# A change to a kernel

A Trainium2 kernel in Tile. Each change is traced through the code before it is run; then its result is given, and at the end why.

## The inputs

From the reference program:

~~~python
kernel_name = 'mk_conv_preact_d2_conv_nchw8_5b6c1f'
def setup_inputs(seed: int = 0):
    np.random.seed(seed)
    _w = jnp.asarray
    def _rec_inputs():
        import jax
        import jax.numpy as jnp
        _gk = jax.random.key(seed)
        x = 0.4999 + 0.2886 * jax.random.normal(jax.random.fold_in(_gk, 1), (32, 8, 256, 256), jnp.float32)
        return x
    x = _rec_inputs()
    def _L0_conv_setup():
        import jax, jax.numpy as jnp
        import numpy as np
        B, C_IN, C_OUT, HID, H, W = (32, 8, 8, 128, 256, 256)
        R, EPS, BETA, STEPS = (3.9, 0.3, 0.15, 15)
        GATE_HID = 8
        def _conv(x, w, b=None, groups=1):
            kh, kw = (w.shape[-2], w.shape[-1])
            y = jax.lax.conv_general_dilated(x, w, window_strides=(1, 1), padding=[(kh // 2, kh // 2), (kw // 2, kw // 2)], dimension_numbers=('NCHW', 'OIHW', 'NCHW'), feature_group_count=groups)
            if b is not None:
                y = y + b[None, :, None, None]
            return y
        key = jax.random.key(seed)
        ks = jax.random.split(key, 10)
        x = jax.random.uniform(ks[0], (B, C_IN, H, W), dtype=jnp.float32)
        K_raw = jnp.abs(jax.random.uniform(ks[1], (C_OUT, 1, 3, 3), dtype=jnp.float32))
        K_local = K_raw / K_raw.sum(axis=(-1, -2), keepdims=True)
        s = 0.05
        Wp = jax.random.normal(ks[2], (HID, C_IN, 3, 3), dtype=jnp.float32) * s
        bp = jax.random.normal(ks[3], (HID,), dtype=jnp.float32) * s
        Wu = jax.random.normal(ks[4], (C_OUT, HID, 1, 1), dtype=jnp.float32) * s
        bu = jax.random.normal(ks[5], (C_OUT,), dtype=jnp.float32) * s
        gate_in = C_IN + 2 * C_OUT
        Wg1 = jax.random.normal(ks[6], (GATE_HID, gate_in, 3, 3), dtype=jnp.float32) * s
        bg1 = jax.random.normal(ks[7], (GATE_HID,), dtype=jnp.float32) * s
        Wg2 = jax.random.normal(ks[8], (C_OUT, GATE_HID, 1, 1), dtype=jnp.float32) * s
        bg2 = jax.random.normal(ks[9], (C_OUT,), dtype=jnp.float32) * s
        return dict(x=x, K_local=K_local, Wp=Wp, bp=bp, Wu=Wu, bu=bu, Wg1=Wg1, bg1=bg1, Wg2=Wg2, bg2=bg2)
    _L0_conv_all = _L0_conv_setup()
    _L0_conv_in = {k: v for k, v in _L0_conv_all.items() if k in ('K_local', 'Wp', 'bp', 'Wu', 'bu', 'Wg1', 'bg1', 'Wg2', 'bg2', )}
    del _L0_conv_all
    def _L1_conv_setup():
        import jax
        import jax.numpy as jnp
        from jax import lax
        import numpy as np
        MAX_Q = 127.0
        def _quantize(v, scale):
            return jnp.clip(jnp.round(v * scale), -MAX_Q, MAX_Q)
        key = jax.random.key(seed)
        kx, kw, kb = jax.random.split(key, 3)
        x = jax.random.normal(kx, (32, 8, 384, 384), dtype=jnp.float32)
        weight = jax.random.normal(kw, (8, 8, 3, 3), dtype=jnp.float32) * 0.1
        bias = jax.random.normal(kb, (8,), dtype=jnp.float32) * 0.01
        return {'x': x, 'weight': weight, 'bias': bias}
    _L1_conv_all = _L1_conv_setup()
    _L1_conv_in = {k: v for k, v in _L1_conv_all.items() if k in ('weight', 'bias', )}
    del _L1_conv_all
    return {
        "x": x,
        "L0_conv_K_local": _L0_conv_in["K_local"],
        "L0_conv_Wp": _L0_conv_in["Wp"],
        "L0_conv_bp": _L0_conv_in["bp"],
        "L0_conv_Wu": _L0_conv_in["Wu"],
        "L0_conv_bu": _L0_conv_in["bu"],
        "L0_conv_Wg1": _L0_conv_in["Wg1"],
        "L0_conv_bg1": _L0_conv_in["bg1"],
        "L0_conv_Wg2": _L0_conv_in["Wg2"],
        "L0_conv_bg2": _L0_conv_in["bg2"],
        "L1_conv_weight": _L1_conv_in["weight"],
        "L1_conv_bias": _L1_conv_in["bias"],
    }
~~~

## The kernel

This version passes the check below. Parts that the changes do not touch are left out, as marked.

~~~python
from contextlib import ExitStack
import numpy as np
import concourse.bass as bass
import concourse.tile as tile
from concourse import mybir
from concourse._compat import with_exitstack
F32 = mybir.dt.float32
BF16 = mybir.dt.bfloat16
F32R = mybir.dt.float32r
AF = mybir.ActivationFunctionType
ALU = mybir.AluOpType
AX = mybir.AxisListType
DRAM = bass.MemoryType.DRAM
PSUM = bass.MemoryType.PSUM
P = 128
C = 8
H = W = 256
HID = 128
R_CML, EPS_CML, BETA, STEPS = 3.9, 0.3, 0.15, 15
GN_EPS = 1e-5
MAX_Q = 127.0
ROUND = 1.5 * 2.0**23
NB = 19
STEP = 14
PW = W + 2
PROWS = 268
ROW = 2 * C * PW
R4 = 32
NT = 9
TSTEP = 28
NJ = W // 4
GB = 4
NBUF = 3 * GB
FLOOR = -1.0e12
K_M, K_A, K_B, K_MASK, K_JUNK, K_GRP = 0, 384, 512, 640, 644, 646
K_COLS = 650
def _constants():
# ... lines 38 to 42 left out
    same = (c[:, None] // 2) == (c[None, :] // 2)
# ... lines 44 to 54 left out
    for g in range(4):
        k[:, K_GRP + g] = c // 2 == g
    return k
def _patches(kl):
    q, r = np.arange(P) // R4, 2 * (np.arange(P) % 16) + np.arange(P) // 16 % 2
    dq, ky = q[:, None] - q[None, :], r[:, None] - r[None, :] + 1
    upper = (q >= 2)[:, None] & np.ones((P, P), bool)
    kxs = [dq + 2, dq, np.where(upper, dq - 2, dq + 4)]
    out, centre = np.zeros((P, kl.shape[0], 3, P), np.float32), np.zeros((P, 3, P), np.float32)
    for i, kx in enumerate(kxs):
        ok = (kx >= 0) & (kx <= 2) & (ky >= 0) & (ky <= 2)
        for c in range(kl.shape[0]):
            out[:, c, i, :] = np.where(ok, kl[c][ky.clip(0, 2), kx.clip(0, 2)], 0.0)
        centre[:, i, :] = (kx == 1) & (ky == 1)
    return out, centre
@with_exitstack
def kernel_body(
# ... lines 72 to 85 left out
):
    nc = tc.nc
    B = x.shape[0]
    V, S, G, T = nc.vector, nc.scalar, nc.gpsimd, nc.tensor
    def dram_ap(t, offset, dims):
        return bass.AP(t.tensor, t.offset + offset, dims)
    cp = ctx.enter_context(tc.tile_pool(name="const", bufs=1))
    dp = ctx.enter_context(tc.tile_pool(name="scratch", bufs=1, space=DRAM))
    masks = cp.tile([P, 4], F32, name="masks")
    sel_a = cp.tile([P, P], F32, name="sel_a")
    sel_b = cp.tile([P, P], F32, name="sel_b")
    avg = cp.tile([P, P], F32, name="avg")
    mhalf = cp.tile([P, 4], F32, name="mhalf")
    lw = cp.tile([P, C, 3, P], F32, name="lw")
    junk = cp.tile([P, 2], F32, name="junk")
    grp = cp.tile([P, 4], F32, name="grp")
    mean_x = cp.tile([P, B, 4], F32, name="mean_x")
    rstd_x = cp.tile([P, B, 4], F32, name="rstd_x")
    gw = cp.tile([P, 9, P], F32, name="gw")
    gw2 = cp.tile([P, P], F32, name="gw2")
    qw = cp.tile([P, 3, P], BF16, name="qw")
    wp_hi = cp.tile([P, 3, HID], F32R, name="wp_hi")
    wp_lo = cp.tile([P, 3, HID], F32R, name="wp_lo")
    wu_z = cp.tile([HID, 56], F32, name="wu_z")
    bp_sb = cp.tile([P, 1], F32, name="bp_sb")
    bv = cp.tile([P, 4], F32, name="bv")
    sw = cp.tile([P, 1], F32, name="sw")
    mean_y = cp.tile([P, B], F32, name="mean_y")
    rstd_y = cp.tile([P, B], F32, name="rstd_y")
    dev_y = cp.tile([P, B], F32, name="dev_y")
    zt = cp.tile([P, 64], F32, name="zt")
    xp_s = [dp.tile([PROWS, 2, C, PW], F32, name=f"xp_s{i}") for i in range(NBUF)]
    xq_s = [dp.tile([C, H, 4, NJ], F32, name=f"xq_s{i}") for i in range(NBUF)]
    cm_s = [dp.tile([PROWS, C, W], F32, name=f"cm_s{i}") for i in range(NBUF)]
    nc_s = [dp.tile([PROWS, C, W], F32, name=f"nc_s{i}") for i in range(NBUF)]
    y_s = [dp.tile([PROWS, C, W], F32, name=f"y_s{b}") for b in range(B)]
    with tc.tile_pool(name="prep", bufs=1) as pp, tc.tile_pool(name="prep2", bufs=2) as pp2:
        kt = pp.tile([P, K_COLS], F32, name="kt")
        nc.sync.dma_start(kt, konst)
        nc.sync.dma_start(lw, kloc)
        kc = pp.tile([P, 3, P], F32, name="kc")
        nc.sync.dma_start(kc, kcen)
        g1 = pp.tile([P, 216], F32, name="g1")
        nc.sync.dma_start(g1, wg1)
        g2 = pp.tile([P, C], F32, name="g2")
        nc.sync.dma_start(g2, wg2)
        wl = pp.tile([P, 72], F32, name="wl")
        nc.sync.dma_start(wl, w1)
        wp32 = pp.tile([P, 3, HID], F32, name="wp32")
# ... lines 135 to 146 left out
        ):
            k = 64 if w == W else 43
            for row, m in ((0, 1), (257, 5), (262, 5), (267, 1)):
                borders.append(
                    (
                        dram_ap(t, row * n * w, [[w, m * n], [k, w // k], [1, k]]),
                        zt[: m * n, :k].unsqueeze(1).to_broadcast([m * n, w // k, k]),
                    )
                )
        for _ in range(4 * GB):
            nc.scalar.dma_start(*borders.pop(0))
        V.tensor_copy(masks, kt[:, K_MASK : K_MASK + 4])
        V.tensor_copy(junk, kt[:, K_JUNK : K_JUNK + 2])
        V.tensor_copy(grp, kt[:, K_GRP : K_GRP + 4])
        V.tensor_copy(sel_a, kt[:, K_A : K_A + P])
# ... lines 162 to 164 left out
        lin = -R_CML * (1.0 - BETA)
        V.tensor_scalar(kc, kc, lin * (1.0 - EPS_CML), None, ALU.mult)
        for c in range(C):
            V.scalar_tensor_tensor(lw[:, c], lw[:, c], lin * EPS_CML, kc, ALU.mult, ALU.add)
        def blocks(dst, src, off):
            for dy in range(3):
                t = kt[:, K_M + dy * P : K_M + (dy + 1) * P].rearrange("p (r o) -> p r o", o=C)
                w = src[:, off(dy) : off(dy) + C].unsqueeze(1).to_broadcast([P, 16, C])
                if dy == 0:
                    V.tensor_tensor(dst.rearrange("p (r o) -> p r o", o=C), t, w, ALU.mult)
                else:
                    tmp = pp2.tile([P, P], F32, name="tmp", tag="tmp")
                    V.tensor_tensor(tmp.rearrange("p (r o) -> p r o", o=C), t, w, ALU.mult)
                    V.tensor_tensor(dst, dst, tmp, ALU.add)
        for s in range(3):
            for dx in range(3):
                blocks(gw[:, s * 3 + dx, :], g1, lambda dy: ((s * 3 + dy) * 3 + dx) * C)
        V.tensor_tensor(
            gw2.rearrange("p (r o) -> p r o", o=C),
            kt[:, K_M + P : K_M + 2 * P].rearrange("p (r o) -> p r o", o=C),
            g2.unsqueeze(1).to_broadcast([P, 16, C]),
            ALU.mult,
        )
        wmax = pp.tile([P, 1], F32, name="wmax")
        V.tensor_reduce(wmax, wl, AX.X, ALU.max, apply_absolute_value=True)
        wall = pp.tile([P, 1], F32, name="wall")
        G.partition_all_reduce(wall, wmax, P, bass.bass_isa.ReduceOp.max)
        V.reciprocal(sw, wall)
        V.tensor_scalar(sw, sw, MAX_Q, None, ALU.mult)
        V.tensor_scalar(wl, wl, sw, None, ALU.mult)
        V.tensor_scalar(wl, wl, ROUND, ROUND, ALU.add, ALU.subtract)
        V.tensor_scalar(wl, wl, MAX_Q, -MAX_Q, ALU.min, ALU.max)
        for dx in range(3):
            t32 = pp2.tile([P, P], F32, name="t32", tag="t32")
            blocks(t32, wl, lambda dy: (dy * 3 + dx) * C)
            V.tensor_copy(qw[:, dx, :], t32)
    with ExitStack() as one:
        one.enter_context(tc.manual_schedule(engines={mybir.EngineType.PE}))
        pool = lambda name, bufs, **kw: one.enter_context(
            tc.tile_pool(name=name, bufs=bufs, reuse_waits="tile", **kw)
        )
        hp, xp, sp2, gp, bp2 = pool("hp", 12), pool("xp", 4), pool("sp2", 1), pool("gp", 3), pool("bp2", 2)
        st, imp, wk, wk1, np_ = pool("st", 2), pool("imp", 3), pool("wk", 2), pool("wk1", 2), pool("np", 1)
        ps_c, ps_a = pool("ps_c", 6, space=PSUM), pool("ps_a", 2, space=PSUM)
        fixed = lambda shape, name, dt=F32: np_.tile(shape, dt, name=name)
        hi, lo = fixed([P, 2, 2, PW], "hi", F32R), fixed([P, 2, 2, PW], "lo", F32R)
# ... lines 211 to 219 left out
        TU = 2 * NT
        m_a = [fixed([P, TU, NJ + 2], f"m_a{i}") for i in range(2)]
        m_b = [fixed([P, TU, NJ + 1], f"m_b{i}") for i in range(2)]
        d_a = [fixed([P, TU, NJ], f"d_a{i}") for i in range(4)]
        d_b = [fixed([P, TU, NJ + 1], f"d_b{i}") for i in range(4)]
        for t in m_a:
            G.memset(t[:, :, 0], 0.0)
            G.memset(t[:, :, NJ + 1], 0.0)
        for t in d_b:
            G.memset(t[:, :, 0], 0.0)
            G.memset(t[:, :, NJ], 0.0)
        def normalise(jobs):
            def begin(b, gs):
                xrs = []
                for g in gs:
                    xr = xp.tile([P, 2, 2, W], F32, name="xr", tag="xr")
                    nc.sync.dma_start(
                        xr.rearrange("p c h w -> p (c h) w"),
                        dram_ap(x, (b * C + 2 * g) * H * W, [[W, P], [P * W, 4], [1, W]]),
                    )
                    xrs.append(xr)
                return b, gs, xrs
            def take(b, gs, xrs):
                mv = st.tile([P, 2, 2], F32, name="mv", tag="mv")
                stats = st.tile([P, 2, 2, 6], F32, name="stats", tag="stats")
                for i, xr in enumerate(xrs):
                    for j in range(2):
                        V.bn_stats(stats[:, i, j, :], xr[:, j].rearrange("p h w -> p (h w)"))
                    V.bn_aggr(mv[:, i, :], stats[:, i].rearrange("p j s -> p (j s)"))
                return b, gs, xrs, mv
            def scale(b, gs, xrs, mv):
                n = len(gs)
                m = mean_x[:, b, gs[0] : gs[0] + n]
                pm = ps_c.tile([P, 512], F32, name="pm", tag="pt")
                T.matmul(pm[:, 0:n], avg, mv[:, :n, 0], start=True, stop=True)
                V.tensor_copy(m, pm[:, 0:n])
                e = st.tile([P, 2], F32, name="e", tag="e")[:, :n]
                V.tensor_tensor(e, mv[:, :n, 0], m, ALU.subtract)
                V.tensor_tensor(e, e, e, ALU.mult)
                V.tensor_tensor(e, e, mv[:, :n, 1], ALU.add)
                return e
            def stores(b, g, xq):
                for h in range(2):
# ... lines 263 to 266 left out
                for h in range(2):
                    for j, src in enumerate((hi, lo)):
                        nc.sync.dma_start(
                            dram_ap(
# ... lines 271 to 273 left out
                            ),
                            src.bitcast(F32)[:, :, h, :],
                        )
                ready.add((b, g))
            def end(b, gs, xrs, e):
                n = len(gs)
                pv = ps_c.tile([P, 512], F32, name="pv", tag="pt")
                T.matmul(pv[:, 0:n], avg, e, start=True, stop=True)
                rstd = rstd_x[:, b, gs[0] : gs[0] + n]
                V.tensor_scalar(rstd, pv[:, 0:n], GN_EPS, None, ALU.add)
                G.tensor_tensor(rstd, rstd, mhalf[:, 0:n], ALU.pow)
                for g, xr in zip(gs, xrs):
                    flat = xr.rearrange("p c h w -> p (c h w)")
                    V.tensor_scalar(
                        flat, flat, mean_x[:, b, g : g + 1], rstd_x[:, b, g : g + 1],
                        ALU.subtract, ALU.mult,
                    )
                    xq = sp2.tile([P, 2, 2, 4, NJ], F32, name="xq", tag="xq")
                    S.activation(
                        xq.rearrange("p c h q j -> p (c h) q j"),
                        xr.rearrange("p c h (j q) -> p (c h) q j", q=4),
                        AF.Copy,
                    )
                    inner = lambda t: t[:, :, :, 1 : 1 + W]
                    V.tensor_copy(inner(hi), xr)
                    G.tensor_tensor(inner(lo), xr, inner(hi).bitcast(F32), ALU.subtract)
                    yield 0.5
                    stores(b, g, xq)
                    yield 0.5
            ahead = None
            for job in [*jobs, None]:
                now = begin(*job) if job else None
                yield 0.5
                if ahead:
                    e = scale(*ahead)
                    yield 1.0
                    yield from end(*ahead[:3], e)
                ahead = take(*now) if job else None
                yield 0.5
        NG = B // GB
        ready = set()
        def lattice(g):
            def load(u):
                c, out, dmas = u % C, [], []
                assert all((u // C * GB + i, c // 2) in ready for i in range(GB))
                for s in range(2):
                    i = (2 * u + s) % 4
                    da, db = d_a[i], d_b[i]
                    for k in range(2):
                        src = xq_s[((u // C) * GB + 2 * s + k) % NBUF]
                        ts = slice(NT * k, NT * k + NT)
                        for i in range(8):
                            q, odd = divmod(i, 2)
                            dims = [[2 * W, 16], [TSTEP * W, NT], [1, NJ]]
                            dmas.append(
                                (
                                    da[16 * i : 16 * i + 16, ts, :],
                                    dram_ap(src, (c * H + odd) * W + q * NJ, dims),
                                )
                            )
                    dmas.append((db[R4:, :, 0:NJ], da[: P - R4, :, :]))
                    dmas.append((db[:R4, :, 1 : 1 + NJ], da[P - R4 :, :, :]))
                    out.append((da, db))
                return out, dmas
            def begin(ds, ts):
                (da, _), (_, db) = ds
                V.scalar_tensor_tensor(
                    m_a[0][:, ts, 1 : 1 + NJ], da[:, ts, :], 1.0, da[:, ts, :], ALU.subtract, ALU.mult
                )
                V.scalar_tensor_tensor(m_b[1][:, ts, :], db[:, ts, :], 1.0, db[:, ts, :], ALU.subtract, ALU.mult)
                for t in (*ds[0], *ds[1]):
                    S.activation(t[:, ts, :], t[:, ts, :], AF.Copy, scale=BETA)
            def store(b, c, fmt, t, k):
                dmas = []
                for q in range(4):
                    o = 1 if fmt == "b" and q == 0 else 0
                    phase = (q if fmt == "a" else (q + 3) % 4) * NJ
                    for odd in range(2):
                        part = R4 * q + 16 * odd
                        dst = dram_ap(
                            cm_s[b % NBUF],
                            ((3 + odd) * C + c) * W + phase,
                            [[2 * C * W, 14], [TSTEP * C * W, NT], [1, NJ]],
                        )
                        dmas.append((dst, t[part + 1 : part + 15, NT * k : NT * k + NT, o : o + NJ]))
                qs = ((0, 4, 0, 0),) if fmt == "a" else ((0, 1, 3, 1), (1, 4, 0, 0))
                for i, row, tile_ in ((0, 0, 0), (15, H - 2, NT - 1)):
                    for q0, q1, phase, o in qs:
                        dst = dram_ap(
                            cm_s[b % NBUF],
                            ((1 + row) * C + c) * W + phase * NJ,
                            [[NJ, q1 - q0], [C * W, 2], [1, NJ]],
                        )
                        dmas.append(
                            (dst, t[R4 * q0 + i : R4 * q1 : 16, NT * k + tile_, o : o + NJ])
                        )
                return dmas
            def background(n):
                for _ in range(min(n, len(later))):
                    nc.sync.dma_start(*later.pop(0))
                    n -= 1
                    issued[0] += 1
                if g == 0 and units.keys() - {0}:
                    for _ in range(min(n, len(borders))):
                        nc.sync.dma_start(*borders.pop(0))
            def exchange(t, k):
                above, below = slice(NT * k, NT * k + NT - 1), slice(NT * k + 1, NT * k + NT)
                nc.sync.dma_start(t[0::16, below, :], t[14::16, above, :])
                nc.sync.dma_start(t[15::16, above, :], t[1::16, below, :])
            tiles = [slice(6 * i, 6 * i + 6) for i in range(3)]
            if g == 0:
                units[0], dmas = load(0)
                for d in dmas:
                    nc.sync.dma_start(*d)
                for ts in tiles:
                    begin(units[0], ts)
            for c in range(C):
                u = g * C + c
                ds = units[u]
                for step in range(STEPS):
                    if step == 7 and u + 1 < NG * C:
                        units[u + 1], dmas = load(u + 1)
                        later.extend(dmas)
                    if step == STEPS - 1:
                        background(len(later))
                    for i, ts in enumerate(tiles):
                        jobs = []
                        for s in range(2):
                            a2b = (step + s) % 2 == 0
                            n = NJ + 1 if a2b else NJ
                            pt = ps_c.tile([P, 512], F32, name="pt", tag="pt")
                            jobs.append((s, a2b, n, pt[:, : 6 * n].rearrange("p (t j) -> p t j", j=n)))
                        for part in range(3):
                            for s, a2b, n, pt in jobs:
                                own = m_a[s][:, ts, 1 : 2 + NJ] if a2b else m_b[s][:, ts, 0:NJ]
                                beside = m_a[s][:, ts, 0 : 1 + NJ] if a2b else m_b[s][:, ts, 1 : 1 + NJ]
                                low = a2b == (part != 1)
                                half = slice(0, 64) if low else slice(64, P)
                                k = 2 if part == 2 else 0 if a2b else 1
                                T.matmul(
                                    pt[half], lw[:, c, k, half], beside if part == 2 else own,
                                    start=part < 2, stop=part > 0,
                                )
                        for s, a2b, n, pt in jobs:
                            gt = gp.tile([P, 6 * (NJ + 1)], F32, name="gt", tag="gt")
                            gt = gt[:, : 6 * n].rearrange("p (t j) -> p t j", j=n)
                            d = ds[s][1 if a2b else 0]
                            V.scalar_tensor_tensor(gt, pt, FLOOR, d[:, ts, :], ALU.max, ALU.add)
                            if step == STEPS - 1:
                                V.tensor_scalar(d[:, ts, :], gt, 0.0001, 1.0 - 0.0001, ALU.max, ALU.min)
                                continue
                            to = m_b[s][:, ts, :] if a2b else m_a[s][:, ts, 1 : 1 + NJ]
                            V.scalar_tensor_tensor(to, gt, 1.0, gt, ALU.subtract, ALU.mult)
                            if a2b:
                                edge = m_b[s][:, ts, 0 : NJ + 1 : NJ]
                                G.tensor_tensor(
                                    edge, edge, junk.unsqueeze(1).to_broadcast([P, 6, 2]), ALU.mult
                                )
                        for s, a2b, n, pt in jobs:
                            for k in range(2):
                                if i != k + 1:
                                    continue
                                if step == STEPS - 1:
                                    b = g * GB + 2 * s + k
                                    later.extend(store(b, c, "b" if a2b else "a", ds[s][1 if a2b else 0], k))
                                elif not a2b:
                                    exchange(m_a[s], k)
                        if step == STEPS - 1 and u + 1 in units:
                            begin(units[u + 1], ts)
                        background(3)
                    yield 5.91
            stored[g] = issued[0] + len(later)
            if g == NG - 1:
                background(len(later))
        ROWS = ((2, 4, 10, 12, 3, 5, 11, 13), (1, 6, 8, 14, 7, 9))
        FIRST, LAST = (2, 4, 10, 12), (1, 7, 9, 14)
        RUNS = (
            (((2, 4, 0),), ((10, 4, 0),)),
            (((6, 2, 0), (1, 1, 2)), ((8, 2, 0), (14, 1, 2))),
        )
        def rows(b, p, part):
            im = imp.tile([P, 2, 4, PW], F32R, name="im", tag="im")
            if p == 9:
                for q in range(2):
                    nc.sync.dma_start(
                        im.bitcast(F32)[64 * q : 64 * q + 48, 0, :2, :],
                        dram_ap(xp_s[b % NBUF], (252 + 2 * q) * ROW, [[PW, 48], [ROW, 2], [1, PW]]),
                    )
                return im
            for q, runs in enumerate(RUNS[part]):
                for first, n, at in runs:
                    for k in range(2):
                        nc.sync.dma_start(
                            im.bitcast(F32)[64 * q : 64 * q + 48, k, at : at + n, :],
                            dram_ap(
                                xp_s[b % NBUF],
                                (28 * p + STEP * k + first - 1) * ROW,
                                [[PW, 48], [ROW, n], [1, PW]],
                            ),
                        )
            return im
        loaded = {}
        def nca(b):
            def hidden(pair):
                phs = [ps_c.tile([P, 512], F32, name="ph", tag="pt") for _ in pair]
                n = pair[0].shape[1] * W
                for dx in range(3):
                    for w in (wp_hi, wp_lo):
                        for i, (ph, rhs) in enumerate(zip(phs, pair)):
                            T.matmul(
                                ph[:, :n].rearrange("p (h w) -> p h w", w=W),
                                w[64 * i : 64 * i + 48, dx, :],
                                rhs[:, :, dx : dx + W],
                                start=(dx == 0 and w is wp_hi),
                                stop=(dx == 2 and w is wp_lo),
                            )
                hs = []
                for ph in phs:
                    h = hp.tile([P, 512], F32, name="h", tag="h")
                    S.activation(h[:, :n], ph[:, :n], AF.Relu, bias=bp_sb)
                    hs.append(h)
                return hs
            def place(acc, rr, h, cols, first, last):
                g, i = rr // 4, rr % 4
                T.matmul(
                    acc[32 * g : 32 * g + 32, :cols], wu_z[:, 24 - 8 * i : 56 - 8 * i], h,
                    start=first, stop=last,
                )
            def products(acc, part, hs):
                for rr in ROWS[part]:
                    place(acc, rr, hs[rr], 512, rr in FIRST, rr in LAST)
            pend = done = None
            def drain():
                acc, p, part, hs = pend
                products(acc, part, hs)
                if part == 1:
                    o = wk.tile([P, 2, W], F32, name="nca", tag="nca", bufs=3)
                    S.activation(
                        o, acc.rearrange("p (k w) -> p k w", w=W), AF.Sigmoid, bias=bv[:, 2:3]
                    )
                    return (
                        dram_ap(
                            nc_s[b % NBUF],
# ... lines 517 to 522 left out
            for p in range(9):
                for part in range(2):
                    im = ahead
                    ahead = rows(b, p + part, 1 - part)
                    hs = {}
                    for i in range(4 - part):
                        two = hidden([im[64 * q : 64 * q + 48, :, i, :] for q in range(2)])
                        for q, runs in enumerate(RUNS[part]):
                            first, n, at = runs[0] if i < runs[0][1] else runs[1]
                            hs[first + i - at] = two[q]
                        if i == 1 and pend:
                            if done:
# ... lines 535 to 537 left out
                            yield 4.8
                        elif i == 1 or i == 3 - part:
                            yield 1.4 * (i % 2 + 1)
                    if part == 0:
                        acc = ps_a.tile([P, 512], F32, name="acc", tag="acc")
                    pend = (acc, p, part, hs)
            im = ahead
            if all((b + 1, g) in ready for g in range(4)):
# ... lines 546 to 552 left out
            acc = ps_a.tile([P, 512], F32, name="acc", tag="acc")
# ... lines 554 to 556 left out
            o = wk.tile([P, 2, W], F32, name="nca", tag="nca", bufs=3)
# ... lines 558 to 560 left out
        def scales(b):
            sc = st.tile([P, 4], F32, name="sc", tag="sc")
            pick = st.tile([P, 4], F32, name="pick", tag="pick")
            for i, t in enumerate((mean_x, rstd_x)):
                V.tensor_tensor(pick, t[:, b, :], grp, ALU.mult)
                V.tensor_reduce(sc[:, i : i + 1], pick, AX.X, ALU.add)
            for i in range(2):
                V.tensor_tensor(sc[:, 2 + i : 3 + i], sc[:, 0:1], masks[:, 2 + i : 3 + i], ALU.mult)
            return sc
        def stage(b, p, sc):
            k0, n = 2 * p, (2 if p < 9 else 1)
            xnb, cmb, nb = xnbs[p % 2], cmbs[(10 * b + p) % 3], nbs[(10 * b + p) % 3]
            nc.sync.dma_start(
# ... lines 574 to 576 left out
            cq = bp2.tile([P, 2, W], F32, name="cq", tag="cq")
# ... lines 578 to 581 left out
            xb = bp2.tile([P, 2, W], F32, name="xb", tag="xb", bufs=3)
            if p in (0, 9):
                G.memset(xb, 0.0)
            for k in range(n):
                r0, r1_ = (1 if k0 + k == 0 else 0), (16 if k0 + k < NB - 1 else 5)
                nc.sync.dma_start(
                    xb[r0 * C : r1_ * C, k, :],
# ... lines 589 to 593 left out
                )
            return xnb, xb, cmb, nb, cq, k0, n, sc
        def arrange(xnb, xb, cmb, nb, cq, k0, n, sc):
            for k in range(n):
# ... lines 598 to 601 left out
            for k in range(n):
                i = 2 if k0 + k == 0 else 3 if k0 + k == NB - 1 else 0
                V.tensor_scalar(
                    xnb[:, k, 1 : 1 + W], xb[:, k, :], sc[:, i : i + 1], sc[:, 1:2],
                    ALU.subtract, ALU.mult,
                )
            d = wk1.tile([P, 2, W], F32, name="d", tag="d")
            nin = nb[:, :n, 1 : 1 + W]
            G.tensor_tensor(d[:, :n, :], cmb[:, :n, 1 : 1 + W], nin, ALU.subtract)
            G.tensor_tensor(xb[:, :n, :], xb[:, :n, :], nin, ALU.add)
            return xnb, cmb, nb, d, xb
        staged = {}
        def begin_gate(b):
            sc = scales(b)
            return sc, stage(b, 0, sc)
        def gate(b):
            st_a = st.tile([P, 9, 6], F32, name="st_a", tag="st_a")
            st_b = st.tile([P, 6], F32, name="st_b", tag="st_b")
            mx = st.tile([P, 10], F32, name="mx", tag="mx")
            mn = st.tile([P, 10], F32, name="mn", tag="mn")
            def finish(p, r1, d, f):
                k0, n = 2 * p, (2 if p < 9 else 1)
                cols = n * W
                three = lambda t: t[:, :cols].rearrange("p (k w) -> p k w", w=W)
                pg = ps_c.tile([P, 512], F32, name="pg", tag="pt")
                for half in (slice(0, 64), slice(64, P)):
                    T.matmul(pg[half, :cols], gw2[:, half], r1[:, :cols], start=True, stop=True)
                gt = wk.tile([P, 512], F32, name="gate", tag="gate", bufs=3)
                S.activation(gt[:, :cols], pg[:, :cols], AF.Sigmoid, bias=bv[:, 1:2])
                y = gt
                V.tensor_tensor(three(y), three(gt), d[:, :n, :], ALU.mult)
                V.tensor_tensor(three(y), three(y), f[:, :n, :], ALU.add)
                rows = STEP if p < 9 else 4
                to_store = (
                    dram_ap(
# ... lines 637 to 639 left out
                )
                V.bn_stats(st_a[:, p, :] if p < 9 else st_b, y[:, :cols])
                V.tensor_reduce(mx[:, p : p + 1], y[:, :cols], AX.X, ALU.max)
                V.tensor_reduce(mn[:, p : p + 1], y[:, :cols], AX.X, ALU.min)
                return to_store
            last = done = None
            if b not in staged:
                staged[b] = begin_gate(b)
                yield 2.0
                staged[b] = staged[b][0], arrange(*staged[b][1])
            sc, ahead = staged.pop(b)
            for p in range(10):
                n = 2 if p < 9 else 1
                xnb, cmb, nb, d, f = ahead
                pa = ps_a.tile([P, 512], F32, name="pa", tag="acc")
                three = pa[:, : n * W].rearrange("p (k w) -> p k w", w=W)
                i = 0
                for s, t in ((0, xnb), (1, cmb), (2, nb)):
                    if s == 2 and p < 9:
                        ahead = arrange(*ahead)
                    elif s == 2 and b + 1 in staged:
                        staged[b + 1] = staged[b + 1][0], arrange(*staged[b + 1][1])
                    for dx in range(3):
                        for half in (slice(0, 64), slice(64, P)):
                            T.matmul(
                                three[half], gw[:, s * 3 + dx, half], t[:, :n, dx : dx + W],
                                start=(i == 0), stop=(i == 8),
                            )
# ... lines 668 to 672 left out
                    if s == 0 and p < 9:
                        ahead = stage(b, p + 1, sc)
                    elif s == 0 and (b + 1) % GB:
                        staged[b + 1] = begin_gate(b + 1)
                    if s == 1 and sums:
                        sums.pop(0)()
                    if s == 2:
                        r1 = wk.tile([P, 512], F32, name="r1", tag="r1")
                        S.activation(r1[:, : n * W], pa[:, : n * W], AF.Relu, bias=bv[:, 0:1])
                        last = (p, r1, d, f)
                    yield 3.5 if s == 0 and p else 2.6
            if done:
                nc.sync.dma_start(*done)
# ... lines 686 to 688 left out
            ma = st.tile([P, 2], F32, name="ma", tag="ma")
            mb = st.tile([P, 2], F32, name="mb", tag="mb")
            e = st.tile([P, 2], F32, name="e2", tag="e2")
            m, rstd = mean_y[:, b : b + 1], rstd_y[:, b : b + 1]
            def total(a, c):
                pm = ps_c.tile([P, 512], F32, name="pm", tag="pt")
                T.matmul(pm[:, 0:1], sel_a, a, start=True, stop=False)
                T.matmul(pm[:, 0:1], sel_b, c, start=False, stop=True)
                return pm[:, 0:1]
            def gather():
                V.bn_aggr(ma, st_a.rearrange("p k s -> p (k s)"))
                V.bn_aggr(mb, st_b)
            def means():
                V.tensor_copy(m, total(ma[:, 0:1], mb[:, 0:1]))
                for i, t in enumerate((ma, mb)):
                    V.tensor_tensor(e[:, i : i + 1], t[:, 0:1], m, ALU.subtract)
                    V.tensor_tensor(e[:, i : i + 1], e[:, i : i + 1], e[:, i : i + 1], ALU.mult)
                    V.tensor_tensor(e[:, i : i + 1], e[:, i : i + 1], t[:, 1:2], ALU.add)
            def deviations():
                V.tensor_scalar(rstd, total(e[:, 0:1], e[:, 1:2]), GN_EPS, None, ALU.add)
                G.tensor_tensor(rstd, rstd, mhalf[:, 0:1], ALU.pow)
                d = st.tile([P, 6], F32, name="dv", tag="dv")
# ... lines 711 to 715 left out
                for i in range(2):
                    lo_, hi_ = d[:, 2 * i + 1 : 2 * i + 2], d[:, 2 * i : 2 * i + 1]
                    V.tensor_scalar(lo_, lo_, -1.0, None, ALU.mult)
                    V.tensor_tensor(d[:, 4 + i : 5 + i], hi_, lo_, ALU.max)
                    V.tensor_tensor(
                        d[:, 4 + i : 5 + i], d[:, 4 + i : 5 + i], masks[:, i : i + 1], ALU.mult
                    )
                V.tensor_tensor(d[:, 4:5], d[:, 4:5], d[:, 5:6], ALU.max)
                V.tensor_tensor(dev_y[:, b : b + 1], d[:, 4:5], rstd, ALU.mult)
            sums.extend((gather, means, deviations))
        def chain(*gens):
            for gen in gens:
                yield from gen
        def together(main, t_main, filler, t_filler):
            done_m = done_f = 0.0
            for w in main:
                done_m += w
                while filler and done_f * t_main < done_m * t_filler:
                    try:
                        done_f += next(filler)
                    except StopIteration:
                        filler = None
            if filler:
                for _ in filler:
                    pass
        def both(a, t_a, b, t_b):
            done_a = done_b = 0.0
            while a or b:
                if b is None or a and done_a * t_b <= done_b * t_a:
                    w = next(a, None)
                    if w is None:
                        a = None
                        continue
                    done_a += w
                else:
                    w = next(b, None)
                    if w is None:
                        b = None
                        continue
                    done_b += w
                yield w
        def prep(g, groups=((0, 1), (2, 3))):
            return normalise([(b, gs) for gs in groups for b in range(g * GB, g * GB + GB)])
        def images(f, g):
            for b in range(g * GB, g * GB + GB):
                yield from f(b)
        units, later, issued, stored, sums = {}, [], [0], {}, []
        def after(g, gen):
            while issued[0] < stored[g]:
                yield 4.0
            yield from gen
        T_NCA, T_GATE, T_PREP, T_LATTICE = 520.0, 340.0, 34.0, 8 * 45 * 1.97
# ... lines 768 to 784 left out
    with ExitStack() as two:
        two.enter_context(tc.manual_schedule())
        pool = lambda name, bufs, **kw: two.enter_context(
            tc.tile_pool(name=name, bufs=bufs, reuse_waits="tile", **kw)
# ... lines 789 to 791 left out
        def load(b):
            y = yp.tile([P, NB, W], F32, name="yb", tag="yb")
            (nc.sync if b < 4 else nc.scalar).dma_start(
                y, dram_ap(y_s[b], 0, [[W, P], [STEP * C * W, NB], [1, W]])
            )
            return y
        ys = {b: load(b) for b in range(4)}
        gmax = sp.tile([P, 1], F32, name="gmax")
        V.tensor_reduce(gmax, dev_y, AX.X, ALU.max)
        gall = sp.tile([P, 1], F32, name="gall")
        G.partition_all_reduce(gall, gmax, P, bass.bass_isa.ReduceOp.max)
        sx = sp.tile([P, 1], F32, name="sx")
        V.reciprocal(sx, gall)
        V.tensor_scalar(sx, sx, MAX_Q, None, ALU.mult)
        inv = sp.tile([P, 1], F32, name="inv")
        V.tensor_tensor(inv, sx, sw, ALU.mult)
        V.reciprocal(inv, inv)
        qs = sp.tile([P, B], F32, name="qs")
        V.tensor_scalar(qs, rstd_y, sx, None, ALU.mult)
        qwm = sp.tile([P, 2, 3, P], BF16, name="qwm")
        for i in range(2):
            V.tensor_scalar(qwm[:, i], qw, masks[:, 2 + i : 3 + i], None, ALU.mult)
        qt = [[qp.tile([P, n, PW], BF16, name=f"qt{i}{j}") for j, n in enumerate((10, 9))] for i in range(2)]
        for t in (*qt[0], *qt[1]):
            G.memset(t[:, :, 0], 0.0)
            G.memset(t[:, :, PW - 1], 0.0)
        HALVES = ((0, 10), (10, NB))
        def scaled(b, y, h):
            h0, h1 = HALVES[h]
            t = tp.tile([P, 10, W], F32, name="tq", tag="tq")[:, : h1 - h0, :]
            V.tensor_scalar(
                t, y[:, h0:h1, :], mean_y[:, b : b + 1], qs[:, b : b + 1], ALU.subtract, ALU.mult
            )
            V.tensor_scalar(t, t, ROUND, ROUND - MAX_Q, ALU.add, ALU.max)
            return t
        def quantised(b, t, h):
            for k0, k1 in ((0, 10),) if h == 0 else ((0, 8), (8, 9)):
                V.tensor_scalar(
                    qt[b % 2][h][:, k0:k1, 1 : 1 + W], t[:, k0:k1, :], ROUND + MAX_Q, ROUND,
                    ALU.min, ALU.subtract,
                )
        def convolved(b, h):
            h0, h1 = HALVES[h]
            o = op.tile([P, 10, W], F32, name="ob", tag="ob")
            for k0 in range(0, h1 - h0, 2):
                n = min(2, h1 - h0 - k0)
                pt = ps.tile([P, 512], F32, name="pt2", tag="pt2")
# ... lines 839 to 853 left out
        def store(queue, b, o, h, ks):
            for k in ks:
                rows = STEP if k < NB - 1 else 4
                queue.dma_start(
                    dram_ap(out, b * C * H * W + STEP * k * W, [[W, rows], [H * W, C], [1, W]]),
                    o[C : C + rows * C, k - HALVES[h][0], :],
                )
# ... lines 861 to 886 left out
):
# ... lines 888 to 890 left out
    rep = lambda v: np.tile(v, (16, 1))
# ... lines 892 to 914 left out
    aps = [
        nc.dram_tensor(f"in_{k}_dram", v.shape, mybir.dt.from_np(v.dtype), kind="ExternalInput").ap()
        for k, v in ins.items()
    ]
    aps.append(nc.dram_tensor("out_0_dram", a(x).shape, F32, kind="ExternalOutput").ap())
# ... lines 920 to 924 left out
~~~

## The check

Each version is built for the chip and then run in the instruction-level simulator with its race detector on. The run must end, and the outputs must be finite and agree with the reference within bounds. A version can fail by a data race, a semaphore race, a deadlock, NaN or inf, wrong values, a read of memory that it has not written, or a refusal by the build. The simulator fills memory that was never written with NaN and refuses most reads of bytes that still belong to an earlier tile. Tile gives a tile its slot at its first write; tiles of one tag take their slots in the order in which the code first writes them, while other ready work may be reordered; a deadlock over slots is found when the kernel is built. The race detector takes semaphore waits and drains, with what follows from them, as order. Queue order serves between TensorE's matmuls and transposes, except in the row-tile case below; on another engine it does not order a compute instruction's write after an earlier compute instruction's read, whatever the distance. It also counts as data races, when nothing orders them, two engines on one PSUM bank and 32-partition quadrant, reads included; two matmuls from different row tiles of one tiling mode into one bank and quadrant; and two Pool instructions in which different Q7 cores both read or both write the same 16 partitions, the cores being counted from each operand's start partition. A wait on an engine's compute instruction covers its earlier compute instructions. Most reads of SBUF or PSUM bytes last written under another tensor's name are refused, padding included.

## Change 1, to the kernel above

~~~diff
--- before.py
+++ after.py
@@ -312,6 +312,7 @@
                 yield 0.5
         NG = B // GB
         ready = set()
+        firsts, begun = tc.alloc_semaphore("firsts"), {0: 0}
         def lattice(g):
             def load(u):
                 c, out, dmas = u % C, [], []
@@ -380,7 +381,8 @@
                 above, below = slice(NT * k, NT * k + NT - 1), slice(NT * k + 1, NT * k + NT)
                 nc.sync.dma_start(t[0::16, below, :], t[14::16, above, :])
                 nc.sync.dma_start(t[15::16, above, :], t[1::16, below, :])
-            tiles = [slice(6 * i, 6 * i + 6) for i in range(3)]
+            cuts = (0, 5, 9, 14, 18)
+            tiles = [slice(a, b) for a, b in zip(cuts, cuts[1:])]
             if g == 0:
                 units[0], dmas = load(0)
                 for d in dmas:
@@ -396,27 +398,47 @@
                         later.extend(dmas)
                     if step == STEPS - 1:
                         background(len(later))
+                    def job(i, s):
+                        a2b = (step + s) % 2 == 0
+                        n = NJ + 1 if a2b else NJ
+                        w = tiles[i].stop - tiles[i].start
+                        pt = ps_c.tile([P, 512], F32, name="pt", tag="pt")
+                        return s, a2b, n, pt[:, : w * n].rearrange("p (t j) -> p t j", j=n)
+                    def blocks_of(i, one, diagonal, first):
+                        s, a2b, n, pt = one
+                        ts = tiles[i]
+                        own = m_a[s][:, ts, 1 : 2 + NJ] if a2b else m_b[s][:, ts, 0:NJ]
+                        beside = m_a[s][:, ts, 0 : 1 + NJ] if a2b else m_b[s][:, ts, 1 : 1 + NJ]
+                        k = 0 if a2b else 1
+                        low, high = slice(0, 64), slice(64, P)
+                        if diagonal:
+                            parts = ((low, low, k, own), (high, high, k, own))
+                        elif a2b:
+                            parts = ((low, high, k, own), (high, low, 2, beside))
+                        else:
+                            parts = ((high, low, k, own), (low, high, 2, beside))
+                        for src, dst, w, rhs in parts:
+                            mm = T.matmul(
+                                pt[dst], lw[src, c, w, dst], rhs[src], start=first, stop=not first
+                            )
+                            if first:
+                                mm.then_inc(firsts, 1)
+                                begun[0] += 1
+                                begun[i, s] = begun[0]
+                            elif src is parts[0][0]:
+                                mm._wait_ge(firsts, begun[i, s])
                     for i, ts in enumerate(tiles):
-                        jobs = []
-                        for s in range(2):
-                            a2b = (step + s) % 2 == 0
-                            n = NJ + 1 if a2b else NJ
-                            pt = ps_c.tile([P, 512], F32, name="pt", tag="pt")
-                            jobs.append((s, a2b, n, pt[:, : 6 * n].rearrange("p (t j) -> p t j", j=n)))
-                        for part in range(3):
-                            for s, a2b, n, pt in jobs:
-                                own = m_a[s][:, ts, 1 : 2 + NJ] if a2b else m_b[s][:, ts, 0:NJ]
-                                beside = m_a[s][:, ts, 0 : 1 + NJ] if a2b else m_b[s][:, ts, 1 : 1 + NJ]
-                                low = a2b == (part != 1)
-                                half = slice(0, 64) if low else slice(64, P)
-                                k = 2 if part == 2 else 0 if a2b else 1
-                                T.matmul(
-                                    pt[half], lw[:, c, k, half], beside if part == 2 else own,
-                                    start=part < 2, stop=part > 0,
-                                )
+                        if i % 2 == 0:
+                            pair = [[job(j, s) for s in range(2)] for j in (i, i + 1)]
+                            with tc.tile_critical(sync_engine=mybir.EngineType.PE):
+                                for first in (True, False):
+                                    for j in range(2):
+                                        for s, one in enumerate(pair[j]):
+                                            blocks_of(i + j, one, (s == 0) == first, first)
+                        jobs = pair[i % 2]
                         for s, a2b, n, pt in jobs:
                             gt = gp.tile([P, 6 * (NJ + 1)], F32, name="gt", tag="gt")
-                            gt = gt[:, : 6 * n].rearrange("p (t j) -> p t j", j=n)
+                            gt = gt[:, : (ts.stop - ts.start) * n].rearrange("p (t j) -> p t j", j=n)
                             d = ds[s][1 if a2b else 0]
                             V.scalar_tensor_tensor(gt, pt, FLOOR, d[:, ts, :], ALU.max, ALU.add)
                             if step == STEPS - 1:
@@ -427,11 +449,11 @@
                             if a2b:
                                 edge = m_b[s][:, ts, 0 : NJ + 1 : NJ]
                                 G.tensor_tensor(
-                                    edge, edge, junk.unsqueeze(1).to_broadcast([P, 6, 2]), ALU.mult
+                                    edge, edge, junk.unsqueeze(1).to_broadcast([P, ts.stop - ts.start, 2]), ALU.mult
                                 )
                         for s, a2b, n, pt in jobs:
                             for k in range(2):
-                                if i != k + 1:
+                                if i != 2 * k + 1:
                                     continue
                                 if step == STEPS - 1:
                                     b = g * GB + 2 * s + k
~~~

### Trace

1. Hunks in order.
- Hunk 1: a hand semaphore `firsts` from `tc.alloc_semaphore` and a counter dict `begun`.
- Hunk 2: `tiles` becomes four slices 0:5, 5:9, 9:14, 14:18 of the TU = 18 axis; `begin` and `background(3)` follow it.
- Hunk 3: `job` and `blocks_of`; four `pt` tiles (tag "pt", `ps_c`, 6 slots) per pair; K = 64 matmuls on row halves; `then_inc(firsts, 1)` and `_wait_ge`; all inside `tc.tile_critical(sync_engine=PE)`.
- Hunk 4: `gt` width and `junk` broadcast use the slice width.
- Hunk 5: exchange/store trigger becomes `i == 2k+1`.

2. Shapes. The widest job has w = 5, n = 65: 325 fp32 columns, within one bank of 512. `gt` holds 6·65 = 390 ≥ 325. Operands `lw[src, c, w, dst]` and `rhs[src]` are SBUF fp32 starting at partition 0 or 64, and outputs start at PSUM partition 0 or 64. These match the tile positions that the Trainium skill, "TensorE: Matmul & The Clock Gate", allows.

3. Is the arithmetic the same? Old a2b job: part 0 low out = lw[:,0,low]·own; part 1 high out = lw[:,0,high]·own; part 2 low out += lw[:,2,low]·beside.
New a2b: (low,low,0,own), (high,high,0,own), (low,high,0,own), (high,low,2,beside). Dropped blocks are src high→dst low with k = 0, and src low→dst low with k = 2.
In `_patches`, dq = q[src] − q[dst]. For k = 0, kx = dq+2. Src q in {2,3} and dst q in {0,1} give dq ≥ 1, so kx ≥ 3 and the block is zero. For k = 2 with src low, kx = dq+4 with dq in −1..1, so kx ≥ 3, zero again.
Old b2a: high out = lw[:,1,high]·own, low out = lw[:,1,low]·own, high out += lw[:,2,high]·beside. Dropped: src low→dst high with k = 1, where dq ≤ −1 and kx < 0, zero; src high→dst high with k = 2, where kx = dq−2 ≤ −1, zero. `centre` uses the same kx and is zero there too. Only zero blocks disappear, so the sums are unchanged.

4. Accumulation flags. Diagonal pass: dst low, dst high. Off-diagonal pass: dst high and low (or low and high). Each 64-partition half gets exactly one `start=True` matmul and one later `start=False`. The start clears bits only on its own two quadrants, and each job has its own bank. s = 0 runs diagonal first and s = 1 off-diagonal first; either order sums the same two products. No group clears another's bits.

5. Row-tile conflicts. Dst low is written by src low in one pass and by src high in the other, so two row tiles hit the same bank and quadrants. The check says queue order does not serve here. Inside one pass the two matmuls of a job write different quadrants, and different jobs use different banks. The hazard is only first pass against second pass of the same job.

6. Semaphore values. First pair, step 0: first pass issues 8 matmuls, each +1. `begun[0] += 1` uses key 0 and `begun[i, s]` uses tuple keys, so they do not clash. begun[0,0] = 2, [0,1] = 4, [1,0] = 6, [1,1] = 8. Second pass: the first matmul of each job waits ≥ 2, 4, 6, 8. Second pair: 10, 12, 14, 16 under keys (2,·), (3,·). `src is parts[0][0]` is true only for part 0, since the two parts use `low` and `high` objects that differ. Job (0,0): its wait ≥ 2 covers both of its first-pass matmuls. Part 1 carries no wait but sits behind the waiting matmul on PE; the same TensorE page states matmuls start and end in program order, and the detector takes what follows from a wait as order. All increments come from one engine in program order, so the n-th increment is always the same matmul, and each wait names increments already issued before it. No wait is ambiguous and none is unsatisfiable.

7. Counter range. Per step 16 increments; 15 steps × 8 channels × NG = 8 groups gives 960 steps and a final value of 15,360. The semaphore is never cleared, so there is no clear to race with. The Trainium skill does not say what the largest semaphore value is; this stays open and is not derived from the code.

8. Consecutive critical sections: can a slot be reused unordered? A section takes 4 of the 6 "pt" slots. Its readers, the `V.scalar_tensor_tensor(gt, pt, ...)` lines, are written after the section and need no later PE work. Within a step no `yield` occurs until `yield 5.91`, so other users of "pt" (`ph` two at a time, `pm`, `pv`, `pg`) are interleaved only between steps, each with its reader traced right behind it. Pair 2 needs 4 slots while pair 1 holds 4: two free, two released once the V reads of i = 0 finish. Those reads need no PE work after pair 1, so no cycle forms. A reused bank's last writer is covered through V's read, which waited on the earlier section. In the new section the first writes to a reused bank are first-pass matmuls, inside the section that waits on the release.

9. Exchange timing. Image k occupies TU columns 9k..9k+8. k = 0 is complete after i = 1 (0:9), and k = 1 after i = 3 (9:18), matching `i != 2*k+1`. Matmuls of step t read `m_a[s]` only when a2b, while `exchange(m_a[s], k)` follows a not-a2b step that wrote it, so no matmul of that step reads the exchanged tensor. In the next step pair 1 reads columns 0:9 after exchange 0, and pair 2 reads 9:18 after exchange 1, each traced earlier. These are tile accesses with Tile-made waits at the section boundary.

10. Last step. `begin(units[u+1], ts)` overwrites `m_a[0]` and `m_b[1]` at ts. Step 14: s = 0 has a2b true (reads m_a[0]), s = 1 reads m_b[1]. At i = 0 the section has already read 0:9; `begin` writes 0:5, then 5:9. Pair 2 reads 9:18 at i = 2 before `begin` writes 9:14 and 14:18. All 18 columns are written once. Stores of `d` for image k are queued after its last slice is clamped. For g = 0 the initial `begin` loop covers 0:18, so nothing unwritten is read.

11. Removed block: three matmul parts with no manual waits. V, G and DMA instructions stay outside the section and keep automatic waits. `background(3)` now runs four times per step, issuing queued DMAs earlier, still under tracking; `background(len(later))` flushes at step 14. The driver lines 768 to 784 and parts of `drain`, `nca` and `finish` are left out and are not guessed at.

12. Weighing. No printed line gives a certain fault. The riskiest new access is the second-pass matmul from the other row tile into the same bank and quadrants, closed by `mm._wait_ge(firsts, begun[i, s])` with values 2, 4, 6, 8 matched to the increments. Remaining possibilities, in order: a build refusal over the hand semaphore, its 15,360 count or the critical section under the manual schedule; a race flag on the unwaited part 1; a slot deadlock. The forecast is a pass.

Verdict before the run: it passes the check (chance of passing: 62 in 100).

### Result

The version passed the check.

## Why change 1 passed

A near version failed with a data race:

~~~text
PsumBankConflict: PSUM bank conflict (core 0): PE WRITE(pt_585) and the earlier PE WRITE(pt_585) both use PSUM bank 1, partitions 64-95, and nothing orders them: the earlier instruction is PE instruction #10 and engine PE is only synchronized with PE instructions through #8. PSUM collision: two Tensor Engine matmuls from different row tiles (stationary operands at SBUF partitions 64 and 0, tiling mode 64x64) write the same PSUM bank quadrant (partitions 64-127 and 64-127) without ordering. The PE array runs different row tiles of one tiling mode concurrently; on trn2 this is NRT error 1004 (PSUM_COLLISION) at 4 or more fp32 columns per matmul and silently wrong sums at 1-2 columns.
[cut]
~~~

From that version to this one (the hunks that bear on the fault; 3 others are left out):

~~~diff
--- before.py
+++ after.py
@@ -313,4 +313,5 @@
         NG = B // GB
         ready = set()
+        firsts, begun = tc.alloc_semaphore("firsts"), {0: 0}
         def lattice(g):
             def load(u):
@@ -416,22 +419,25 @@
                             parts = ((high, low, k, own), (low, high, 2, beside))
                         for src, dst, w, rhs in parts:
-                            T.matmul(
+                            mm = T.matmul(
                                 pt[dst], lw[src, c, w, dst], rhs[src], start=first, stop=not first
                             )
-                    work = []
-                    def turn(i, first):
-                        if first:
-                            work.append([job(i, s) for s in range(2)])
-                        x0, x1 = work[i]
-                        for s, one in ((0, x0), (1, x1)):
-                            blocks_of(i, one, (s == 0) == first, first)
-                    TURNS = (((0, True), (1, True), (0, False)), ((2, True), (1, False)), ((2, False),))
+                            if first:
+                                mm.then_inc(firsts, 1)
+                                begun[0] += 1
+                                begun[i, s] = begun[0]
+                            elif src is parts[0][0]:
+                                mm._wait_ge(firsts, begun[i, s])
                     for i, ts in enumerate(tiles):
-                        for t in TURNS[i]:
-                            turn(*t)
-                        jobs = work[i]
+                        if i % 2 == 0:
+                            pair = [[job(j, s) for s in range(2)] for j in (i, i + 1)]
+                            with tc.tile_critical(sync_engine=mybir.EngineType.PE):
+                                for first in (True, False):
+                                    for j in range(2):
+                                        for s, one in enumerate(pair[j]):
+                                            blocks_of(i + j, one, (s == 0) == first, first)
+                        jobs = pair[i % 2]
                         for s, a2b, n, pt in jobs:
                             gt = gp.tile([P, 6 * (NJ + 1)], F32, name="gt", tag="gt")
-                            gt = gt[:, : 6 * n].rearrange("p (t j) -> p t j", j=n)
+                            gt = gt[:, : (ts.stop - ts.start) * n].rearrange("p (t j) -> p t j", j=n)
                             d = ds[s][1 if a2b else 0]
                             V.scalar_tensor_tensor(gt, pt, FLOOR, d[:, ts, :], ALU.max, ALU.add)
~~~

The change splits each K = 128 matmul into 64-row blocks, so each half of a `pt` bank is written from two row tiles. In `blocks_of`, `dst` high receives `(high, high, k, own)` in the diagonal pass and a `low`-source block in the other. The passing kernel used full-height `lw[:, c, k, half]`, where queue order sufficed.

The rule comes from the check, the message and the Trainium skill, "PSUM — Partial Sum Buffer", which agree: different row tiles of one tiling mode writing one bank and quadrant need explicit synchronisation.

The near version separated the passes by issue order alone (`TURNS`). Its message names stationary operands at partitions 64 and 0 writing partitions 64-127. That is likely the first s = 0 job: `(high, high, k, own)` as PE instruction #10, then `(low, high, k, own)` with six matmuls between them and PE synchronised only through #8.

Here every first-pass matmul carries `mm.then_inc(firsts, 1)`, and the first second-pass matmul of each job carries `mm._wait_ge(firsts, begun[i, s])`. The thresholds 2, 4, 6, 8 in the first pair cover both first-pass writes of each job, and the job's second matmul follows the waiting one on PE. The four-slice `cuts` supply the pairs for each section. The chip is not run.

The trace in hindsight. Steps 5 and 6 decided it: they named the row-tile conflict and closed it with the waits 2, 4, 6, 8. The zero-block argument of step 3 and the count 960 × 16 = 15,360 of step 7 recount correctly.

Step 1 is false in listing "Hunk 5": the change has four hunks, with the `gt` width in the third and the `junk` broadcast and trigger together in the fourth.

Steps 8 and 9 rested on a guess about Tile's waits at a `tile_critical` boundary; step 11 named left-out lines. The result settles, for build and simulator only, the hand semaphore, the unwaited second matmul and the slot count. The semaphore's range on the chip is not run.

To carry over. When a matmul is split into row-tile blocks of one tiling mode that accumulate into the same PSUM bank and quadrant, check that a wait or an explicit drain on PE orders the later block after the earlier matmuls, and where it is a wait, recount the threshold. Spacing them apart in the PE queue does not order them.
